# A change to a kernel

A Trainium2 kernel in raw Bass. Each change is traced through the code before it is run; then its result is given, and at the end why.

## The inputs

From the reference program:

~~~python
kernel_name = 'mk_xattn_seq_d2_seqx_r8_d2b663'
~~~

The reference program's inputs, by name, type and shape:

~~~text
x: float32 [32, 128, 128]
ctx_1024: float32 [32, 128, 128]
itok_BxS_0_255: int32 [32, 128]
mask_BxS2_if1: int32 [32, 128]
L0_xattn_Wq: float32 [128, 128]
L0_xattn_bq: float32 [128]
L0_xattn_Wk: float32 [128, 128]
L0_xattn_bk: float32 [128]
L0_xattn_Wv: float32 [128, 128]
L0_xattn_bv: float32 [128]
L0_xattn_Wo: float32 [128, 128]
L0_xattn_bo: float32 [128]
L0_xattn_ln_gamma: float32 [128]
L0_xattn_ln_beta: float32 [128]
L1_xattn_gamma_q: float32 [128]
L1_xattn_gamma_kv: float32 [128]
L1_xattn_Wq: float32 [128, 128]
L1_xattn_Wk: float32 [128, 128]
L1_xattn_Wv: float32 [128, 128]
L1_xattn_Wo: float32 [128, 128]
~~~

## The kernel

This version passes the check below. Parts that the changes do not touch are left out, as marked.

~~~python
from contextlib import ExitStack
import concourse.bass as bass
from concourse import mybir
ALU = mybir.AluOpType
ACT = mybir.ActivationFunctionType
AX = mybir.AxisListType
F32 = mybir.dt.float32
BF16 = mybir.dt.bfloat16
I32 = mybir.dt.int32
LN_EPS = 1e-5
RMS_EPS = 1.1920929e-07
DEN_EPS = 1e-6
MASKED = -1e9
GROUP = 4
UNROLL = 2 * GROUP
TERMS = 6
Q_RUNS = ((0, 3), (3, 2), (5, 1))
K_RUNS = ((0, 3), (3, 2), (5, 1))
class Step:
    def __init__(self, base, it=None):
        self.base, self.it = base, it
        self.s = base % GROUP
    def b(self, lag):
        return Count(self.base + lag, UNROLL, self.it)
    def g(self, lag):
        return Count(self.base // GROUP + lag, UNROLL // GROUP, self.it)
class Count:
    def __init__(self, first, stride, it):
        self.first, self.stride, self.it = first, stride, it
    def within(self, n):
        return 0 <= self.first < n
    def value(self, times=1, plus=0):
        v = self.first * times + plus
        if self.it is None:
            return max(v, 0)
        assert v > 0
        return v + self.it * (self.stride * times)
    def half(self):
        return Count(self.first // 2, self.stride // 2, self.it)
def xattn_kernel(nc, x, xT_in, ctx, cT_in, idx, mask, w_qk, w_rest, cols_in, rows_in, out):
    B, S, D = x.shape
    H = 16
    HD = D // H
    T = H // 2
    NG = B // GROUP
    GT = GROUP * S
    E_ROWS = TERMS * HD
    MASK_ROW = 2 * E_ROWS
    M_ROW = MASK_ROW + 1
    A_ROWS = MASK_ROW + 1
    B_ROWS = M_ROW + 2
    CH = 4
    SCALE = float(HD) ** -0.5
    FLOOR_SCALE = DEN_EPS * HD
    SETUP_OPS = 14
    P = 128
    assert S == P and D == P and NG >= 8 and NG % 2 == 0
    es = ExitStack()
    with es:
        def sb(name, shape, dt=F32):
            return es.enter_context(nc.sbuf_tensor(name, shape, dt))
        def sem(name):
            return es.enter_context(nc.semaphore(name))
        def sems(name, n):
            return [sem(f"{name}{i}") for i in range(n)]
        q_scr = [nc.dram_tensor(f"q_scr{i}", [TERMS, D, GT], BF16).ap() for i in range(2)]
        k_scr = [nc.dram_tensor(f"k_scr{i}", [TERMS, D, GT], BF16).ap() for i in range(2)]
# ... lines 68 to 103 left out
        m_hi = sb("m_hi", [H, P], BF16)
        m_lo = sb("m_lo", [H, P], BF16)
        probs = [sb(f"probs{i}", [P, CH, 4 * P]) for i in range(2)]
        pvs = sb("pvs", [P, 2, P])
        rden = sb("rden", [P, T, 2])
        on = sb("on", [P, P])
        onT = sb("onT", [P, P])
        xb = [sb(f"xb{i}", [P, P]) for i in range(2)]
        y = sb("y", [P, P])
        bn = sb("bn", [P, 6])
# ... lines 114 to 116 left out
        rstd = sb("rstd", [P, 1])
        nmr = sb("nmr", [P, 1])
        zero = sb("zero", [P, 1])
        t1 = sb("t1", [P, P])
# ... lines 121 to 125 left out
        floor = sb("floor", [P, 1])
        x1T = sb("x1T", [P, P])
        q1 = sb("q1", [P, P])
        prodk = sb("prodk", [P, 3 * H, HD])
        s48 = sb("s48", [P, 3 * H])
        w48 = sb("w48", [P, 3, H])
        den = sb("den", [P, H])
        denm = sb("denm", [P, H])
        rec = sb("rec", [P, H])
        wn = sb("wn", [P, 3, H])
        prodv = sb("prodv", [P, 3, P])
        o1a = sb("o1a", [P, P])
        o1 = sb("o1", [P, P])
        o1T = sb("o1T", [P, P])
        def bank(name):
            return es.enter_context(nc.psum_tensor(name, [P, 512], F32))
        ps_a = [bank("ps_a0"), bank("ps_a1")]
        ps_b = [bank("ps_b0"), bank("ps_b1")]
        ps_tok = bank("ps_tok")
        ps_prep = bank("ps_prep")
        ps_l1 = bank("ps_l1")
# ... lines 147 to 161 left out
        a_ps, a_max, mT_ps, m_hi_ok, m_lo_ok, m_stacked = [sem(n) for n in ("a_ps", "a_max", "mT_ps", "m_hi_ok", "m_lo_ok", "m_stacked")]
        b_ps, exp_ok, pv_ps, pvs_ok = sem("b_ps"), sem("exp_ok"), sem("pv_ps"), sem("pvs_ok")
        tok_ps, rden_ok, on_ok, onT_ps, onT_ok, wo_ps = [sem(n) for n in ("tok_ps", "rden_ok", "on_ok", "onT_ps", "onT_ok", "wo_ps")]
        xb_ok, y_ok, bn_ok, mv_ok, ve_ok, nmu_ok, rstd_ok, nmr_ok, t1_ok, t2_ok, x1_ok = [sem(n) for n in (
            "xb_ok", "y_ok", "bn_ok", "mv_ok", "ve_ok", "nmu_ok", "rstd_ok", "nmr_ok", "t1_ok", "t2_ok", "x1_ok")]
        xssq_ok, floor_ok, o1a_ok = sem("xssq_ok"), sem("floor_ok"), sem("o1a_ok")
        x1T_ps, x1T_ok, q1_ps, q1_ok = sem("x1T_ps"), sem("x1T_ok"), sem("q1_ps"), sem("q1_ok")
        selk_ps, prodk_ok, s48_ok, w48_ok, den_ok, denm_ok, rec_ok, wn_ok = [sem(n) for n in (
            "selk_ps", "prodk_ok", "s48_ok", "w48_ok", "den_ok", "denm_ok", "rec_ok", "wn_ok")]
        selv_ps, prodv_ok, o1_ok, o1T_ps, o1T_ok, wo1_ps, out_ok = [sem(n) for n in (
            "selv_ps", "prodv_ok", "o1_ok", "o1T_ps", "o1T_ok", "wo1_ps", "out_ok")]
        out_stored = sems("out_stored", 2)
        FIRST, LOOP, LAST = -2 * GROUP, UNROLL, B + GROUP
        LOOPS = (B - 2 * GROUP - LOOP) // UNROLL
        def run(eng, step):
            for n in range(FIRST, LOOP):
                step(Step(n))
            with eng.Fori(0, LOOPS) as it:
                for s in range(UNROLL):
                    step(Step(LOOP + s, it))
            for n in range(LOOP + LOOPS * UNROLL, LAST):
                step(Step(n))
        def rows_of(tensor, g):
            at = g.value(GROUP)
            part = tensor[at:at + GROUP] if g.it is None else tensor[bass.ds(at, GROUP)]
            return part.rearrange("b s d -> s b d")
        def columns_of(tensor, g):
            at = g.value(GT)
            return tensor[:, at:at + GT] if g.it is None else tensor[:, bass.ds(at, GT)]
        def bcast_of(tensor, g):
            at = g.value(GT)
            flat = tensor.rearrange("(a b) s -> a (b s)", a=1)
            part = flat[:, at:at + GT] if g.it is None else flat[:, bass.ds(at, GT)]
            return part.to_broadcast([P, GT])
# ... lines 196 to 199 left out
            def write_scratch(scr, parts, runs, repeat, done):
                for i, (t0, n) in enumerate(runs):
                    src = parts[:, i:i + 1, :].to_broadcast([P, n, GT]) if repeat else parts[:, 0:n, :]
                    sp.dma_start(scr[t0:t0 + n].rearrange("t r n -> r t n"), src).then_inc(done, 16)
            def head_rows(scr, e):
                return scr[:, HD * T * e:HD * T * (e + 1), :].rearrange("t (d a) n -> t d (a n)", a=T)
            def load_group(g, p):
                sp.dma_start(xT[p][:, :], columns_of(xT_in, g)).then_inc(x_in[p], 16)
                sp.dma_start(cTk[p][:, :], columns_of(cT_in, g)).then_inc(ck_in[p], 16)
                sp.dma_start(maskb[p][:, :], bcast_of(mask, g)).then_inc(mask_in[p], 16)
            def load_context(g, p):
                sp.dma_start(cg[p][:, :, :], rows_of(ctx, g)).then_inc(c_in[p], 16)
# ... lines 212 to 285 left out
        def _(pool):
            setup = [0]
            def alone(ins):
                ins.then_inc(pool_setup, 1)
                setup[0] += 1
                pool.wait_ge(pool_setup, setup[0])
# ... lines 292 to 309 left out
            def power(dst, base, n, ok):
                return pool.tensor_tensor(dst, base, m_half[:, 0:n], ALU.pow).then_inc(ok, 1)
            def step(st):
# ... lines 313 to 322 left out
                if s == 2 and hot:
                    pool.wait_ge(idx_in[hot_g.first % 2], hot_g.half().value(16, 16))
                    pool.wait_ge(selv_ps, hot_g.value(GROUP, -GROUP))
                b = st.b(0)
                if b.within(B):
# ... lines 328 to 330 left out
                    if b.first == 0:
                        pool.wait_ge(c0_ok, 1)
                    pool.wait_ge(y_ok, b.value(plus=-1))
                    pool.tensor_tensor(xb[b.first % 2][:, :], xres[g.first % 2][:, s, :], c0[:, :], ALU.add).then_inc(xb_ok, 1)
                b = st.b(-3)
                if b.within(B):
                    pool.wait_ge(prodv_ok, b.value(plus=1))
                    pool.tensor_tensor(o1a[:, :], prodv[:, 0, :], prodv[:, 1, :], ALU.add).then_inc(o1a_ok, 1)
                    pool.wait_ge(o1a_ok, b.value(plus=1))
                    pool.wait_ge(o1T_ps, b.value())
                    pool.tensor_tensor(o1[:, :], o1a[:, :], prodv[:, 2, :], ALU.add).then_inc(o1_ok, 1)
                if hot:
                    p, j = hot_g.first % 2, (0 if s == 2 else 1)
                    hot_j = pool.tensor_scalar(onehot[p][:, j, :], idxb[p][:, :], pos[:, j:j + 1], None, ALU.is_equal)
                    if j == 1:
                        hot_j.then_inc(onehot_ok, 1)
                g = st.g(1)
                p = g.first % 2
                if s == 0 and g.within(NG):
                    pool.wait_ge(cssq_ok, g.value(GROUP, GROUP))
                    pool.tensor_tensor(cms[:, :], cssq[p][:, :], eps[:, 0:GROUP], ALU.add).then_inc(cms_ok, 1)
                    pool.wait_ge(cms_ok, g.value(plus=1))
                    pool.wait_ge(kv1_ok, g.value(GROUP, -GROUP))
                    power(crs[p][:, :], cms[:, :], GROUP, crs_ok)
                g = st.g(2)
                if s == 1 and g.within(NG):
                    pool.wait_ge(q_mid, g.value(plus=1))
                    pool.tensor_tensor(q3[:, 2, :], rq[:, :], q3[:, 1, :], ALU.subtract).then_inc(q_lo, 1)
                if s == 3 and g.within(NG):
                    pool.wait_ge(k_hi, g.value(plus=1))
# ... lines 361 to 363 left out
                if b.within(B):
                    pool.wait_ge(xssq_ok, b.value(plus=1))
                    pool.wait_ge(denm_ok, b.value())
                    pool.tensor_tensor(floor[:, :], xssq[:, :], eps[:, GROUP:GROUP + 1], ALU.add).then_inc(floor_ok, 1)
                b = st.b(-1)
                if b.within(B):
                    pool.wait_ge(mv_ok, b.value(plus=1))
                    pool.tensor_tensor(ve[:, :], mv[:, 1:2], eps[:, GROUP + 1:GROUP + 2], ALU.add).then_inc(ve_ok, 1)
                    pool.wait_ge(nmr_ok, b.value())
                    pool.tensor_tensor(nmu[:, :], zero[:, :], mv[:, 0:1], ALU.subtract).then_inc(nmu_ok, 1)
                    pool.wait_ge(ve_ok, b.value(plus=1))
                    pool.wait_ge(t1_ok, b.value())
                    power(rstd[:, :], ve[:, :], 1, rstd_ok)
                    pool.wait_ge(nmu_ok, b.value(plus=1))
                    pool.wait_ge(rstd_ok, b.value(plus=1))
                    pool.tensor_tensor(nmr[:, :], nmu[:, :], rstd[:, :], ALU.mult).then_inc(nmr_ok, 1)
                g = st.g(2)
# ... lines 381 to 385 left out
        def _(pe):
            pe.wait_ge(wqk_in, 16)
            def step(st):
                s = st.s
                cur, ahead, after = st.b(0), st.b(2), st.b(-1)
                def scores_kq(c):
                    if not cur.within(B):
                        return
                    p, at = (cur.first // GROUP) % 2, s * S
                    if c == 0:
                        pe.wait_ge(m_stacked, cur.value(32, 32))
                    pe.wait_ge(exp_ok, cur.value(4, c - 1))
                    for i in range(2):
                        t = 2 * c + i
                        last = nc.tensor.matmul(ps_b[c % 2][:, 2 * P * i:2 * P * (i + 1)],
                                                kst[p][0:B_ROWS, t, at:at + S],
                                                qst[p][0:B_ROWS, t, :, at:at + S], start=True, stop=True)
                    last.then_inc(b_ps, 1)
                def scores_qk(c):
                    if not ahead.within(B):
                        return
                    p, at = (ahead.first // GROUP) % 2, (ahead.first % GROUP) * S
                    if c == 0 and ahead.it is None and ahead.first == 0:
                        pe.wait_ge(ones_in, 16 * 4)
                        pe.wait_ge(pool_setup, SETUP_OPS)
                        pe.wait_ge(wt_ok, 1)
                    if c == 0 and at == 0:
                        gh = st.g(1).half()
                        pe.wait_ge(q_stacked[p], gh.value(32, 32))
                        pe.wait_ge(k_stacked[p], gh.value(48, 48))
                    if c == 0:
                        pe.wait_ge(m_hi_ok, ahead.value())
                        pe.wait_ge(m_lo_ok, ahead.value())
                    else:
                        pe.wait_ge(a_max, ahead.value(4, 0 if c == 1 else c - 1))
                    for h in range(4 * c, 4 * c + 4):
                        t, e = h // 2, h % 2
                        last = nc.tensor.matmul(ps_a[c % 2][:, (h % 4) * P:(h % 4 + 1) * P],
                                                qst[p][0:A_ROWS, t, e, at:at + S],
                                                kst[p][0:A_ROWS, t, at:at + S], start=True, stop=True)
                    last.then_inc(a_ps, 1)
                def max_rows():
                    if ahead.within(B):
                        pe.wait_ge(a_max, ahead.value(4, 4))
                        nc.tensor.matmul(ps_a[0][0:H, 0:P], negmax[:, :], ident[:, :], start=True, stop=True).then_inc(mT_ps, 1)
                def values():
                    if not cur.within(B):
                        return
                    pe.wait_ge(v_ok, cur.value(plus=1))
                    if cur.it is None and cur.first == 0:
                        pe.wait_ge(c0_ok, 1)
                    pe.wait_ge(y_ok, cur.value())
                    for half in range(2):
                        pe.wait_ge(exp_ok, cur.value(4, 2 * half + 2))
                        for e in range(2):
                            for j in range(4):
                                h = 8 * half + 2 * j + e
                                last = nc.tensor.matmul(ps_tok[32 * j:32 * j + 32, P * half:P * (half + 1)],
                                                        vpad[cur.first % 2][:, h, :],
                                                        probs[cur.first % 2][:, h // 4, (h % 4) * P:(h % 4 + 1) * P],
                                                        start=(e == 0), stop=(e == 1))
                    last.then_inc(pv_ps, 1)
                def to_tokens():
                    if after.within(B):
                        pe.wait_ge(pvs_ok, after.value(plus=1))
                        for half in range(2):
                            last = nc.tensor.transpose(ps_tok[:, P * half:P * (half + 1)], pvs[:, half, :], ident[:, :])
                        last.then_inc(tok_ps, 1)
                def to_features():
                    if after.within(B):
                        pe.wait_ge(on_ok, after.value(plus=1))
                        nc.tensor.transpose(ps_tok[:, 0:P], on[:, :], ident[:, :]).then_inc(onT_ps, 1)
                def out_proj0():
                    if after.within(B):
                        pe.wait_ge(onT_ok, after.value(plus=1))
                        nc.tensor.matmul(ps_tok[:, 0:P], onT[:, :], woT, start=True, stop=True).then_inc(wo_ps, 1)
                def l1_transpose():
                    b = st.b(-2)
                    if b.within(B):
                        pe.wait_ge(x1_ok, b.value(plus=1))
                        pe.wait_ge(out_ok, b.value(plus=-1))
                        nc.tensor.transpose(ps_l1[:, 0:P], x1[b.first % 4][:, :], ident[:, :]).then_inc(x1T_ps, 1)
                def l1_query():
                    b = st.b(-2)
                    if b.within(B):
                        pe.wait_ge(x1T_ok, b.value(plus=1))
                        nc.tensor.matmul(ps_l1[:, 0:P], x1T[:, :], wq1T, start=True, stop=True).then_inc(q1_ps, 1)
                def select(which, done):
                    b = st.b(-2 - which)
                    if not b.within(B):
                        return
                    i = b.first % GROUP
                    if which == 0:
                        if i == 0:
                            pe.wait_ge(onehot_ok, st.g(0).value(plus=1))
                            pe.wait_ge(onehot2_ok, st.g(0).value(plus=1))
                        pe.wait_ge(prodv_ok, b.value())
                        pe.wait_ge(kv1_ok, b.value(plus=1))
                    else:
                        pe.wait_ge(prodk_ok, b.value(plus=1))
                    for j in range(3):
                        last = nc.tensor.matmul(ps_sel[:, P * j:P * (j + 1)],
                                                onehot[(b.first // GROUP) % 2][:, j, i * S:(i + 1) * S],
                                                kv1[b.first % 4][:, P * which:P * (which + 1)], start=True, stop=True)
                    last.then_inc(done, 1)
                def l1_out_transpose():
                    b = st.b(-3)
                    if b.within(B):
                        pe.wait_ge(o1_ok, b.value(plus=1))
                        if st.b(-2).within(B):
                            pe.wait_ge(q1_ok, st.b(-2).value(plus=1))
                        else:
                            pe.wait_ge(out_ok, b.value())
                        nc.tensor.transpose(ps_l1[:, 0:P], o1[:, :], ident[:, :]).then_inc(o1T_ps, 1)
                def l1_out_proj():
                    b = st.b(-3)
                    if b.within(B):
                        pe.wait_ge(o1T_ok, b.value(plus=1))
                        nc.tensor.matmul(ps_l1[:, 0:P], o1T[:, :], wo1T, start=True, stop=True).then_inc(wo1_ps, 1)
                def project_ctx():
                    b = st.b(1)
                    if not b.within(B):
                        return
                    i, p = b.first % GROUP, (b.first // GROUP) % 2
                    gb = Step(st.base - 1, st.it).g(2)
                    if s == 1 and gb.within(NG):
                        pe.wait_ge(q_r, gb.value(plus=1))
                    elif s == 2 and gb.within(NG):
                        pe.wait_ge(k_f, gb.value(plus=1))
                    else:
                        pe.wait_ge(kv1_ok, b.value())
                    if i == 0:
                        gh = Count(b.first // GROUP, UNROLL // GROUP, b.it).half()
                        pe.wait_ge(cv_in[p], gh.value(16, 16))
                    nc.tensor.matmul(ps_prep[:, 0:3 * P], cTv[p][:, i * S:(i + 1) * S],
                                     wrest[:, 0:3, :], start=True, stop=True).then_inc(vkv_ps, 1)
                def group_piece():
                    g = st.g(2)
                    if s > 1 or not g.within(NG):
                        return
                    p = g.first % 2
                    if st.b(1).within(B):
                        pe.wait_ge(kv1_ok, st.b(1).value(plus=1))
                    early = st.it is None and st.base < 0
                    k_bank = ps_l1 if early else ps_prep
                    if s == 0:
                        pe.wait_ge(x_in[p], g.half().value(16, 16))
                        pe.wait_ge(q_r, g.value())
                        nc.tensor.matmul(ps_prep[:, :], wqk[:, 0, :], xT[p][:, :], start=True, stop=True).then_inc(q_ps, 1)
                    else:
                        pe.wait_ge(ck_in[p], g.half().value(16, 16))
                        pe.wait_ge(k_f, g.value())
                        nc.tensor.matmul(k_bank[:, :], wqk[:, 1, :], cTk[p][:, :], start=True, stop=True).then_inc(k_ps, 1)
                if st.it is None and st.base == -1:
                    pe.wait_ge(bv_ok, 1)
                    nc.tensor.matmul(ps_tok[:, 0:P], bv_rep[:, :], woT, start=True, stop=True).then_inc(c0_ps, 1)
                scores_kq(0)
                select(1, selv_ps)
                to_tokens()
                scores_qk(0)
                scores_kq(1)
                scores_qk(1)
                l1_transpose()
                scores_kq(2)
                to_features()
                select(0, selk_ps)
                scores_qk(2)
                l1_query()
                scores_kq(3)
                scores_qk(3)
                out_proj0()
                l1_out_transpose()
                project_ctx()
                l1_out_proj()
                values()
                max_rows()
                group_piece()
            run(pe, step)
        @block.scalar
        def _(act):
            with nc.allow_non_contiguous_dma("five numbers a partition, once"):
                act.dma_start(cols[:, :], cols_in).then_inc(vec_in, 16)
            act.wait_ge(vec_in, 16)
            act.activation(bv_rep[:, :], cols[:, 2:3].to_broadcast([P, P]), ACT.Copy).then_inc(bv_ok, 1)
            def scale_weights():
                act.wait_ge(wrest_in, 16)
                kv = wrest[:, 1:3, :].rearrange("p a n -> p (a n)")
                act.activation(kv, kv, ACT.Copy, scale=cols[:, 4:5])
                act.activation(wq1T, wq1T, ACT.Copy, scale=cols[:, 3:4]).then_inc(wt_ok, 1)
            def step(st):
# ... lines 576 to 578 left out
                def exps(c):
                    if cur.within(B):
                        act.wait_ge(b_ps, cur.value(4, c + 1))
                        if c == 0:
                            act.wait_ge(pv_ps, cur.value(plus=-1))
                        act.activation(probs[cur.first % 2][:, c, :], ps_b[c % 2][:, :], ACT.Exp, scale=SCALE).then_inc(exp_ok, 1)
                if st.it is None and st.base == FIRST + 3:
                    scale_weights()
                exps(0)
                exps(1)
                b = st.b(-2)
                if b.within(B):
                    act.wait_ge(x1T_ps, b.value(plus=1))
                    act.wait_ge(q1_ps, b.value())
                    act.activation(x1T[:, :], ps_l1[:, 0:P], ACT.Copy).then_inc(x1T_ok, 1)
                b = st.b(-1)
                if b.within(B):
                    act.wait_ge(onT_ps, b.value(plus=1))
                    act.wait_ge(wo_ps, b.value())
                    act.activation(onT[:, :], ps_tok[:, 0:P], ACT.Copy).then_inc(onT_ok, 1)
                exps(2)
                b = st.b(-2)
                if b.within(B):
                    act.wait_ge(x1_ok, b.value(plus=1))
                    act.wait_ge(floor_ok, b.value())
                    act.wait_ge(xssq_ok, b.value())
                    act.activation(sq_x[:, :], x1[b.first % 4][:, :], ACT.Square, scale=(FLOOR_SCALE / D) ** 0.5, accum_out=xssq[:, :]).then_inc(xssq_ok, 1)
                if s == 1 and g2.within(NG):
                    act.wait_ge(q_r, g2.value(plus=1))
                    act.activation(q3[:, 1, :], rq[:, :], ACT.Copy).then_inc(q_mid, 1)
                b = st.b(-2)
                if b.within(B):
                    act.wait_ge(q1_ps, b.value(plus=1))
                    act.wait_ge(prodk_ok, b.value())
                    act.activation(q1[:, :], ps_l1[:, 0:P], ACT.Copy).then_inc(q1_ok, 1)
                exps(3)
                if s == 3 and g2.within(NG):
                    act.wait_ge(k_r, g2.value(plus=1))
                    act.activation(k3[:, 1, :], rk[:, :], ACT.Copy).then_inc(k_mid, 1)
                if s == 2 and g2.within(NG):
                    act.wait_ge(k_f, g2.value(plus=1))
                    act.wait_ge(k_written, g2.value(48))
                    act.activation(k3[:, 0, :], kf[:, :], ACT.Copy).then_inc(k_hi, 1)
                b = st.b(-3)
                if b.within(B):
                    act.wait_ge(o1T_ps, b.value(plus=1))
                    act.wait_ge(wo1_ps, b.value())
                    act.activation(o1T[:, :], ps_l1[:, 0:P], ACT.Copy).then_inc(o1T_ok, 1)
                b = st.b(1)
                if b.within(B):
                    if b.it is None and b.first == 0:
                        act.wait_ge(vpad_ok, 1)
                    act.wait_ge(vkv_ps, b.value(plus=1))
                    act.wait_ge(pv_ps, b.value(plus=-1))
                    v = vpad[b.first % 2][:, :, :].rearrange("p (t e) c -> p t e c", e=2)
                    src = ps_prep[:, 0:P].rearrange("p (t e d) -> p t e d", e=2, d=HD)
                    act.activation(v[:, :, 0, 0:HD], src[:, :, 0, :], ACT.Copy)
                    act.activation(v[:, :, 1, HD:2 * HD], src[:, :, 1, :], ACT.Copy).then_inc(v_ok, 1)
                b = st.b(1)
                if b.within(B):
                    gb = Count(b.first // GROUP, UNROLL // GROUP, b.it)
                    act.wait_ge(crs_ok, gb.value(plus=1))
                    act.wait_ge(selv_ps, b.value(plus=-3))
                    act.activation(kv1[b.first % 4][:, :], ps_prep[:, P:3 * P], ACT.Copy,
                                   scale=crs[gb.first % 2][:, b.first % GROUP:b.first % GROUP + 1]).then_inc(kv1_ok, 1)
                b = st.b(2 * GROUP - 1)
                if b.within(B):
                    gb = Count(b.first // GROUP, UNROLL // GROUP, b.it)
                    p, i = gb.first % 2, b.first % GROUP
                    if i == 0:
                        act.wait_ge(c_in[p], gb.half().value(16, 16))
                        act.wait_ge(cms_ok, gb.value(plus=-1))
                    act.wait_ge(cssq_ok, b.value())
                    act.activation(sq_c[:, :], cg[p][:, i, :], ACT.Square, scale=float(D) ** -0.5, accum_out=cssq[p][:, i:i + 1]).then_inc(cssq_ok, 1)
                if cur.within(B):
                    act.wait_ge(pv_ps, cur.value(plus=1))
                    act.wait_ge(tok_ps, cur.value())
                    act.activation(pvs[:, :, :].rearrange("p a n -> p (a n)"), ps_tok[:, 0:2 * P], ACT.Copy).then_inc(pvs_ok, 1)
                b = st.b(2)
                if b.within(B):
                    act.wait_ge(mT_ps, b.value(plus=1))
                    act.wait_ge(m_stacked, b.value(32))
                    act.activation(m_hi[:, :], ps_a[0][0:H, 0:P], ACT.Copy).then_inc(m_hi_ok, 1)
                b = st.b(-1)
                if b.within(B):
                    act.wait_ge(rstd_ok, b.value(plus=1))
                    act.wait_ge(nmr_ok, b.value(plus=1))
                    act.wait_ge(t2_ok, b.value())
                    act.activation(t1[:, :], y[:, :], ACT.Identity, bias=nmr[:, :], scale=rstd[:, :]).then_inc(t1_ok, 1)
                if s == 0 and g2.within(NG):
                    act.wait_ge(q_ps, g2.value(plus=1))
                    act.wait_ge(q_written, g2.value(48))
                    act.activation(q3[:, 0, :], ps_prep[:, :], ACT.Identity, bias=cols[:, 0:1]).then_inc(q_hi, 1)
            run(act, step)
        @block.vector
        def _(dve):
            nc.vector.memset(qst[0][0:2 * E_ROWS, :, :, :].rearrange("p t e n -> p (t e n)").bitcast(F32), 0.0).then_inc(qst_zero, 1)
            dve.wait_ge(vec_in, 16)
            def step(st):
# ... lines 678 to 684 left out
                def maxima(c):
                    if ahead.within(B):
                        dve.wait_ge(a_ps, ahead.value(4, c + 1))
                        if c == 0:
                            dve.wait_ge(mT_ps, ahead.value())
                        nc.vector.tensor_reduce(negmax[:, 4 * c:4 * c + 4], ps_a[c % 2][:, :].rearrange("p (h k) -> p h k", h=4),
                                                AX.X, ALU.max, negate=True).then_inc(a_max, 1)
                def max_low():
                    if ahead.within(B):
                        dve.wait_ge(m_hi_ok, ahead.value(plus=1))
                        dve.wait_ge(m_stacked, ahead.value(32))
                        nc.vector.tensor_tensor(m_lo[:, :], ps_a[0][0:H, 0:P], m_hi[:, :], ALU.subtract).then_inc(m_lo_ok, 1)
                c = st.b(-3)
                if c.within(B):
                    dve.wait_ge(wn_ok, c.value(plus=1))
                    dve.wait_ge(selv_ps, c.value(plus=1))
                    dve.wait_ge(o1_ok, c.value())
                    nc.vector.tensor_tensor(prodv[:, :, :].rearrange("p j (h d) -> p (j h) d", d=HD),
                                            ps_sel[:, 0:3 * P].rearrange("p (c d) -> p c d", d=HD),
                                            wn[:, :, :].rearrange("p j h -> p (j h)")[:, :, None].to_broadcast([P, 3 * H, HD]),
                                            ALU.mult).then_inc(prodv_ok, 1)
                a = st.b(-1)
                if a.within(B):
                    pair = ps_tok[:, 0:2 * P].rearrange("p (t c) -> p t c", c=32)
                    dve.wait_ge(tok_ps, a.value(plus=1))
                    nc.vector.reciprocal(rden[:, :, :], pair[:, :, 16:32:HD]).then_inc(rden_ok, 1)
                    dve.wait_ge(rden_ok, a.value(plus=1))
                    dve.wait_ge(onT_ps, a.value())
                    nc.vector.tensor_tensor(on[:, :].rearrange("p (t e d) -> p t e d", e=2, d=HD),
                                            pair[:, :, 0:16].rearrange("p t (e d) -> p t e d", d=HD),
                                            rden[:, :, :, None].to_broadcast([P, T, 2, HD]), ALU.mult).then_inc(on_ok, 1)
                maxima(0)
                maxima(1)
                if s == 1 and g2.within(NG):
                    dve.wait_ge(q_hi, g2.value(plus=1))
                    dve.wait_ge(q_lo, g2.value())
                    nc.vector.scalar_tensor_tensor(out=rq[:, :], in0=ps_prep[:, :], scalar=cols[:, 0:1],
                                                   in1=q3[:, 0, :], op0=ALU.add, op1=ALU.subtract).then_inc(q_r, 1)
                if s == 2 and g2.within(NG):
                    dve.wait_ge(k_ps, g2.value(plus=1))
                    dve.wait_ge(keep_ok, g2.value(plus=1))
                    dve.wait_ge(k_r, g2.value())
                    k_bank = ps_l1 if st.it is None and st.base < 0 else ps_prep
                    nc.vector.scalar_tensor_tensor(out=kf[:, :], in0=k_bank[:, :], scalar=cols[:, 1:2],
                                                   in1=keep[:, :], op0=ALU.add, op1=ALU.mult).then_inc(k_f, 1)
                maxima(2)
                if s == 1 and g2.within(NG):
                    dve.wait_ge(mask_in[g2.first % 2], g2.half().value(16, 16))
                    nc.vector.tensor_scalar(keep[:, :], maskb[g2.first % 2][:, :], 0.0, None, ALU.not_equal).then_inc(keep_ok, 1)
                if s == 2 and g2.within(NG):
                    g1 = st.g(1)
                    if g1.first >= 0:
                        dve.wait_ge(k_stacked[g1.first % 2], g1.half().value(48, 48))
                    nc.vector.tensor_scalar(mrow[0:1, :], maskb[g2.first % 2][0:1, :], 0.0, MASKED / SCALE, ALU.is_equal, ALU.mult).then_inc(mrow_ok, 1)
                g = st.g(1)
                if s == 3 and g.within(NG):
                    if g.first == 0:
                        dve.wait_ge(pool_setup, SETUP_OPS)
                    dve.wait_ge(idx_in[g.first % 2], g.half().value(16, 16))
                    dve.wait_ge(selv_ps, g.value(GROUP, -GROUP))
                    nc.vector.tensor_scalar(onehot[g.first % 2][:, 2, :], idxb[g.first % 2][:, :], pos[:, 2:3], None, ALU.is_equal).then_inc(onehot2_ok, 1)
                maxima(3)
                if a.within(B):
                    dve.wait_ge(wo_ps, a.value(plus=1))
                    dve.wait_ge(xb_ok, a.value(plus=1))
                    dve.wait_ge(t1_ok, a.value())
                    nc.vector.tensor_tensor(y[:, :], ps_tok[:, 0:P], xb[a.first % 2][:, :], ALU.add).then_inc(y_ok, 1)
                if a.within(B):
                    dve.wait_ge(y_ok, a.value(plus=1))
                    nc.vector.bn_stats(bn[:, :], y[:, :]).then_inc(bn_ok, 1)
                    dve.wait_ge(bn_ok, a.value(plus=1))
                    dve.wait_ge(nmu_ok, a.value())
                b = st.b(-2)
                if b.within(B):
                    dve.wait_ge(selk_ps, b.value(plus=1))
                    dve.wait_ge(q1_ok, b.value(plus=1))
                    nc.vector.tensor_tensor(prodk[:, :, :].rearrange("p (j h) d -> p j (h d)", j=3),
                                            ps_sel[:, 0:3 * P].rearrange("p (j n) -> p j n", j=3),
                                            q1[:, None, :].to_broadcast([P, 3, P]), ALU.mult).then_inc(prodk_ok, 1)
                if a.within(B):
                    nc.vector.bn_aggr(mv[:, :], bn[:, :]).then_inc(mv_ok, 1)
                if b.within(B):
                    dve.wait_ge(prodk_ok, b.value(plus=1))
                    nc.vector.tensor_reduce(s48[:, :], prodk[:, :, :], AX.X, ALU.add).then_inc(s48_ok, 1)
                c = st.b(-3)
                if c.within(B):
                    gc = Count(c.first // GROUP, UNROLL // GROUP, c.it)
                    dve.wait_ge(wo1_ps, c.value(plus=1))
                    if c.first % GROUP == 0:
                        dve.wait_ge(out_stored[gc.first % 2], gc.half().value(16))
                    nc.vector.tensor_tensor(outg[gc.first % 2][:, c.first % GROUP, :], ps_l1[:, 0:P],
                                            x1[c.first % 4][:, :], ALU.add).then_inc(out_ok, 1)
                if b.within(B):
                    dve.wait_ge(s48_ok, b.value(plus=1))
                    nc.vector.scalar_tensor_tensor(out=w48[:, :, :].rearrange("p j h -> p (j h)"), in0=s48[:, :], scalar=0.0,
                                                   in1=s48[:, :], op0=ALU.max, op1=ALU.mult).then_inc(w48_ok, 1)
                    dve.wait_ge(w48_ok, b.value(plus=1))
                    nc.vector.tensor_reduce(den[:, :], w48[:, :, :].rearrange("p j h -> p h j"), AX.X, ALU.add).then_inc(den_ok, 1)
                if b.within(B):
                    dve.wait_ge(den_ok, b.value(plus=1))
                    dve.wait_ge(floor_ok, b.value(plus=1))
                    nc.vector.tensor_scalar(denm[:, :], den[:, :], floor[:, :], None, ALU.max).then_inc(denm_ok, 1)
                    dve.wait_ge(denm_ok, b.value(plus=1))
                    nc.vector.reciprocal(rec[:, :], denm[:, :]).then_inc(rec_ok, 1)
                    dve.wait_ge(rec_ok, b.value(plus=1))
                    nc.vector.tensor_tensor(wn[:, :, :], w48[:, :, :], rec[:, None, :].to_broadcast([P, 3, H]), ALU.mult).then_inc(wn_ok, 1)
                max_low()
            run(dve, step)
_WEIGHTS = ('L0_xattn_Wv', 'L1_xattn_Wk', 'L1_xattn_Wv', 'L0_xattn_Wo', 'L1_xattn_Wq', 'L1_xattn_Wo')
_COLS = ('L0_xattn_bv', 'L1_xattn_gamma_q', 'L1_xattn_gamma_kv')
_ROWS = ('L0_xattn_bo', 'L0_xattn_ln_gamma', 'L0_xattn_ln_beta')
def kernel(**inputs):
# ... lines 797 to 803 left out
    def heads(w):
        return w.reshape(8, 2, D // 16, -1).transpose(1, 2, 0, 3).reshape(D, -1)
# ... lines 806 to 819 left out
    for name, v in laid_out.items():
        v = _np.ascontiguousarray(v)
        arrays[f"in_{name}_dram"] = v
        args.append(nc.dram_tensor(f"in_{name}_dram", v.shape, _mybir.dt.from_np(v.dtype), kind="ExternalInput").ap())
    args.append(nc.dram_tensor("out_0_dram", shape, _mybir.dt.float32, kind="ExternalOutput").ap())
# ... lines 825 to 828 left out
~~~

## The check

Each version is built for the chip and then run in the instruction-level simulator with its race detector on. The run must end, and the outputs must be finite and agree with the reference within bounds. A version can fail by a data race, a semaphore race, a deadlock, NaN or inf, wrong values, a read of memory that it has not written, or a refusal by the build. The simulator fills memory that was never written with NaN and refuses most reads of bytes that still belong to an earlier tile. The race detector takes semaphore waits and drains, with what follows from them, as order. Queue order serves between TensorE's matmuls and transposes, except in the row-tile case below; on another engine it does not order a compute instruction's write after an earlier compute instruction's read, whatever the distance. It also counts as data races, when nothing orders them, two engines on one PSUM bank and 32-partition quadrant, reads included; two matmuls from different row tiles of one tiling mode into one bank and quadrant; and two Pool instructions in which different Q7 cores both read or both write the same 16 partitions, the cores being counted from each operand's start partition. A wait on an engine's compute instruction covers its earlier compute instructions. Most reads of SBUF or PSUM bytes last written under another tensor's name are refused, padding included.

## Change 1, to the kernel above

~~~diff
--- before.py
+++ after.py
@@ -332,13 +332,6 @@
                         pool.wait_ge(c0_ok, 1)
                     pool.wait_ge(y_ok, b.value(plus=-1))
                     pool.tensor_tensor(xb[b.first % 2][:, :], xres[g.first % 2][:, s, :], c0[:, :], ALU.add).then_inc(xb_ok, 1)
-                b = st.b(-3)
-                if b.within(B):
-                    pool.wait_ge(prodv_ok, b.value(plus=1))
-                    pool.tensor_tensor(o1a[:, :], prodv[:, 0, :], prodv[:, 1, :], ALU.add).then_inc(o1a_ok, 1)
-                    pool.wait_ge(o1a_ok, b.value(plus=1))
-                    pool.wait_ge(o1T_ps, b.value())
-                    pool.tensor_tensor(o1[:, :], o1a[:, :], prodv[:, 2, :], ALU.add).then_inc(o1_ok, 1)
                 if hot:
                     p, j = hot_g.first % 2, (0 if s == 2 else 1)
                     hot_j = pool.tensor_scalar(onehot[p][:, j, :], idxb[p][:, :], pos[:, j:j + 1], None, ALU.is_equal)
@@ -346,7 +339,7 @@
                         hot_j.then_inc(onehot_ok, 1)
                 g = st.g(1)
                 p = g.first % 2
-                if s == 0 and g.within(NG):
+                if s == 1 and g.within(NG):
                     pool.wait_ge(cssq_ok, g.value(GROUP, GROUP))
                     pool.tensor_tensor(cms[:, :], cssq[p][:, :], eps[:, 0:GROUP], ALU.add).then_inc(cms_ok, 1)
                     pool.wait_ge(cms_ok, g.value(plus=1))
@@ -365,6 +358,13 @@
                     pool.wait_ge(xssq_ok, b.value(plus=1))
                     pool.wait_ge(denm_ok, b.value())
                     pool.tensor_tensor(floor[:, :], xssq[:, :], eps[:, GROUP:GROUP + 1], ALU.add).then_inc(floor_ok, 1)
+                b = st.b(-3)
+                if b.within(B):
+                    pool.wait_ge(prodv_ok, b.value(plus=1))
+                    pool.tensor_tensor(o1a[:, :], prodv[:, 0, :], prodv[:, 1, :], ALU.add).then_inc(o1a_ok, 1)
+                    pool.wait_ge(o1a_ok, b.value(plus=1))
+                    pool.wait_ge(o1T_ps, b.value())
+                    pool.tensor_tensor(o1[:, :], o1a[:, :], prodv[:, 2, :], ALU.add).then_inc(o1_ok, 1)
                 b = st.b(-1)
                 if b.within(B):
                     pool.wait_ge(mv_ok, b.value(plus=1))
@@ -540,24 +540,24 @@
                     pe.wait_ge(bv_ok, 1)
                     nc.tensor.matmul(ps_tok[:, 0:P], bv_rep[:, :], woT, start=True, stop=True).then_inc(c0_ps, 1)
                 scores_kq(0)
-                select(1, selv_ps)
                 to_tokens()
                 scores_qk(0)
                 scores_kq(1)
                 scores_qk(1)
+                select(1, selv_ps)
+                to_features()
                 l1_transpose()
                 scores_kq(2)
-                to_features()
-                select(0, selk_ps)
+                out_proj0()
                 scores_qk(2)
                 l1_query()
                 scores_kq(3)
+                select(0, selk_ps)
                 scores_qk(3)
-                out_proj0()
                 l1_out_transpose()
+                values()
                 project_ctx()
                 l1_out_proj()
-                values()
                 max_rows()
                 group_piece()
             run(pe, step)
@@ -586,16 +586,16 @@
                     scale_weights()
                 exps(0)
                 exps(1)
+                b = st.b(-1)
+                if b.within(B):
+                    act.wait_ge(onT_ps, b.value(plus=1))
+                    act.wait_ge(wo_ps, b.value())
+                    act.activation(onT[:, :], ps_tok[:, 0:P], ACT.Copy).then_inc(onT_ok, 1)
                 b = st.b(-2)
                 if b.within(B):
                     act.wait_ge(x1T_ps, b.value(plus=1))
                     act.wait_ge(q1_ps, b.value())
                     act.activation(x1T[:, :], ps_l1[:, 0:P], ACT.Copy).then_inc(x1T_ok, 1)
-                b = st.b(-1)
-                if b.within(B):
-                    act.wait_ge(onT_ps, b.value(plus=1))
-                    act.wait_ge(wo_ps, b.value())
-                    act.activation(onT[:, :], ps_tok[:, 0:P], ACT.Copy).then_inc(onT_ok, 1)
                 exps(2)
                 b = st.b(-2)
                 if b.within(B):
@@ -603,14 +603,14 @@
                     act.wait_ge(floor_ok, b.value())
                     act.wait_ge(xssq_ok, b.value())
                     act.activation(sq_x[:, :], x1[b.first % 4][:, :], ACT.Square, scale=(FLOOR_SCALE / D) ** 0.5, accum_out=xssq[:, :]).then_inc(xssq_ok, 1)
+                b = st.b(-2)
+                if b.within(B):
+                    act.wait_ge(q1_ps, b.value(plus=1))
+                    act.wait_ge(prodk_ok, b.value())
+                    act.activation(q1[:, :], ps_l1[:, 0:P], ACT.Copy).then_inc(q1_ok, 1)
                 if s == 1 and g2.within(NG):
                     act.wait_ge(q_r, g2.value(plus=1))
                     act.activation(q3[:, 1, :], rq[:, :], ACT.Copy).then_inc(q_mid, 1)
-                b = st.b(-2)
-                if b.within(B):
-                    act.wait_ge(q1_ps, b.value(plus=1))
-                    act.wait_ge(prodk_ok, b.value())
-                    act.activation(q1[:, :], ps_l1[:, 0:P], ACT.Copy).then_inc(q1_ok, 1)
                 exps(3)
                 if s == 3 and g2.within(NG):
                     act.wait_ge(k_r, g2.value(plus=1))
@@ -624,6 +624,16 @@
                     act.wait_ge(o1T_ps, b.value(plus=1))
                     act.wait_ge(wo1_ps, b.value())
                     act.activation(o1T[:, :], ps_l1[:, 0:P], ACT.Copy).then_inc(o1T_ok, 1)
+                if cur.within(B):
+                    act.wait_ge(pv_ps, cur.value(plus=1))
+                    act.wait_ge(tok_ps, cur.value())
+                    act.activation(pvs[:, :, :].rearrange("p a n -> p (a n)"), ps_tok[:, 0:2 * P], ACT.Copy).then_inc(pvs_ok, 1)
+                b = st.b(-1)
+                if b.within(B):
+                    act.wait_ge(rstd_ok, b.value(plus=1))
+                    act.wait_ge(nmr_ok, b.value(plus=1))
+                    act.wait_ge(t2_ok, b.value())
+                    act.activation(t1[:, :], y[:, :], ACT.Identity, bias=nmr[:, :], scale=rstd[:, :]).then_inc(t1_ok, 1)
                 b = st.b(1)
                 if b.within(B):
                     if b.it is None and b.first == 0:
@@ -641,6 +651,11 @@
                     act.wait_ge(selv_ps, b.value(plus=-3))
                     act.activation(kv1[b.first % 4][:, :], ps_prep[:, P:3 * P], ACT.Copy,
                                    scale=crs[gb.first % 2][:, b.first % GROUP:b.first % GROUP + 1]).then_inc(kv1_ok, 1)
+                b = st.b(2)
+                if b.within(B):
+                    act.wait_ge(mT_ps, b.value(plus=1))
+                    act.wait_ge(m_stacked, b.value(32))
+                    act.activation(m_hi[:, :], ps_a[0][0:H, 0:P], ACT.Copy).then_inc(m_hi_ok, 1)
                 b = st.b(2 * GROUP - 1)
                 if b.within(B):
                     gb = Count(b.first // GROUP, UNROLL // GROUP, b.it)
@@ -650,21 +665,6 @@
                         act.wait_ge(cms_ok, gb.value(plus=-1))
                     act.wait_ge(cssq_ok, b.value())
                     act.activation(sq_c[:, :], cg[p][:, i, :], ACT.Square, scale=float(D) ** -0.5, accum_out=cssq[p][:, i:i + 1]).then_inc(cssq_ok, 1)
-                if cur.within(B):
-                    act.wait_ge(pv_ps, cur.value(plus=1))
-                    act.wait_ge(tok_ps, cur.value())
-                    act.activation(pvs[:, :, :].rearrange("p a n -> p (a n)"), ps_tok[:, 0:2 * P], ACT.Copy).then_inc(pvs_ok, 1)
-                b = st.b(2)
-                if b.within(B):
-                    act.wait_ge(mT_ps, b.value(plus=1))
-                    act.wait_ge(m_stacked, b.value(32))
-                    act.activation(m_hi[:, :], ps_a[0][0:H, 0:P], ACT.Copy).then_inc(m_hi_ok, 1)
-                b = st.b(-1)
-                if b.within(B):
-                    act.wait_ge(rstd_ok, b.value(plus=1))
-                    act.wait_ge(nmr_ok, b.value(plus=1))
-                    act.wait_ge(t2_ok, b.value())
-                    act.activation(t1[:, :], y[:, :], ACT.Identity, bias=nmr[:, :], scale=rstd[:, :]).then_inc(t1_ok, 1)
                 if s == 0 and g2.within(NG):
                     act.wait_ge(q_ps, g2.value(plus=1))
                     act.wait_ge(q_written, g2.value(48))
@@ -694,7 +694,36 @@
                         dve.wait_ge(m_hi_ok, ahead.value(plus=1))
                         dve.wait_ge(m_stacked, ahead.value(32))
                         nc.vector.tensor_tensor(m_lo[:, :], ps_a[0][0:H, 0:P], m_hi[:, :], ALU.subtract).then_inc(m_lo_ok, 1)
-                c = st.b(-3)
+                a, b, c = st.b(-1), st.b(-2), st.b(-3)
+                pair = ps_tok[:, 0:2 * P].rearrange("p (t c) -> p t c", c=32)
+                if c.within(B):
+                    dve.wait_ge(s48_ok, c.value(plus=1))
+                    nc.vector.scalar_tensor_tensor(out=w48[:, :, :].rearrange("p j h -> p (j h)"), in0=s48[:, :], scalar=0.0,
+                                                   in1=s48[:, :], op0=ALU.max, op1=ALU.mult).then_inc(w48_ok, 1)
+                maxima(0)
+                if c.within(B):
+                    dve.wait_ge(w48_ok, c.value(plus=1))
+                    nc.vector.tensor_reduce(den[:, :], w48[:, :, :].rearrange("p j h -> p h j"), AX.X, ALU.add).then_inc(den_ok, 1)
+                if a.within(B):
+                    dve.wait_ge(tok_ps, a.value(plus=1))
+                    nc.vector.reciprocal(rden[:, :, :], pair[:, :, 16:32:HD]).then_inc(rden_ok, 1)
+                if c.within(B):
+                    dve.wait_ge(den_ok, c.value(plus=1))
+                    dve.wait_ge(floor_ok, c.value(plus=1))
+                    nc.vector.tensor_scalar(denm[:, :], den[:, :], floor[:, :], None, ALU.max).then_inc(denm_ok, 1)
+                if a.within(B):
+                    dve.wait_ge(rden_ok, a.value(plus=1))
+                    dve.wait_ge(onT_ps, a.value())
+                    nc.vector.tensor_tensor(on[:, :].rearrange("p (t e d) -> p t e d", e=2, d=HD),
+                                            pair[:, :, 0:16].rearrange("p t (e d) -> p t e d", d=HD),
+                                            rden[:, :, :, None].to_broadcast([P, T, 2, HD]), ALU.mult).then_inc(on_ok, 1)
+                if c.within(B):
+                    dve.wait_ge(denm_ok, c.value(plus=1))
+                    nc.vector.reciprocal(rec[:, :], denm[:, :]).then_inc(rec_ok, 1)
+                maxima(1)
+                if c.within(B):
+                    dve.wait_ge(rec_ok, c.value(plus=1))
+                    nc.vector.tensor_tensor(wn[:, :, :], w48[:, :, :], rec[:, None, :].to_broadcast([P, 3, H]), ALU.mult).then_inc(wn_ok, 1)
                 if c.within(B):
                     dve.wait_ge(wn_ok, c.value(plus=1))
                     dve.wait_ge(selv_ps, c.value(plus=1))
@@ -703,18 +732,6 @@
                                             ps_sel[:, 0:3 * P].rearrange("p (c d) -> p c d", d=HD),
                                             wn[:, :, :].rearrange("p j h -> p (j h)")[:, :, None].to_broadcast([P, 3 * H, HD]),
                                             ALU.mult).then_inc(prodv_ok, 1)
-                a = st.b(-1)
-                if a.within(B):
-                    pair = ps_tok[:, 0:2 * P].rearrange("p (t c) -> p t c", c=32)
-                    dve.wait_ge(tok_ps, a.value(plus=1))
-                    nc.vector.reciprocal(rden[:, :, :], pair[:, :, 16:32:HD]).then_inc(rden_ok, 1)
-                    dve.wait_ge(rden_ok, a.value(plus=1))
-                    dve.wait_ge(onT_ps, a.value())
-                    nc.vector.tensor_tensor(on[:, :].rearrange("p (t e d) -> p t e d", e=2, d=HD),
-                                            pair[:, :, 0:16].rearrange("p t (e d) -> p t e d", d=HD),
-                                            rden[:, :, :, None].to_broadcast([P, T, 2, HD]), ALU.mult).then_inc(on_ok, 1)
-                maxima(0)
-                maxima(1)
                 if s == 1 and g2.within(NG):
                     dve.wait_ge(q_hi, g2.value(plus=1))
                     dve.wait_ge(q_lo, g2.value())
@@ -727,7 +744,15 @@
                     k_bank = ps_l1 if st.it is None and st.base < 0 else ps_prep
                     nc.vector.scalar_tensor_tensor(out=kf[:, :], in0=k_bank[:, :], scalar=cols[:, 1:2],
                                                    in1=keep[:, :], op0=ALU.add, op1=ALU.mult).then_inc(k_f, 1)
+                if a.within(B):
+                    dve.wait_ge(wo_ps, a.value(plus=1))
+                    dve.wait_ge(xb_ok, a.value(plus=1))
+                    dve.wait_ge(t1_ok, a.value())
+                    nc.vector.tensor_tensor(y[:, :], ps_tok[:, 0:P], xb[a.first % 2][:, :], ALU.add).then_inc(y_ok, 1)
                 maxima(2)
+                if a.within(B):
+                    dve.wait_ge(y_ok, a.value(plus=1))
+                    nc.vector.bn_stats(bn[:, :], y[:, :]).then_inc(bn_ok, 1)
                 if s == 1 and g2.within(NG):
                     dve.wait_ge(mask_in[g2.first % 2], g2.half().value(16, 16))
                     nc.vector.tensor_scalar(keep[:, :], maskb[g2.first % 2][:, :], 0.0, None, ALU.not_equal).then_inc(keep_ok, 1)
@@ -743,18 +768,9 @@
                     dve.wait_ge(idx_in[g.first % 2], g.half().value(16, 16))
                     dve.wait_ge(selv_ps, g.value(GROUP, -GROUP))
                     nc.vector.tensor_scalar(onehot[g.first % 2][:, 2, :], idxb[g.first % 2][:, :], pos[:, 2:3], None, ALU.is_equal).then_inc(onehot2_ok, 1)
-                maxima(3)
                 if a.within(B):
-                    dve.wait_ge(wo_ps, a.value(plus=1))
-                    dve.wait_ge(xb_ok, a.value(plus=1))
-                    dve.wait_ge(t1_ok, a.value())
-                    nc.vector.tensor_tensor(y[:, :], ps_tok[:, 0:P], xb[a.first % 2][:, :], ALU.add).then_inc(y_ok, 1)
-                if a.within(B):
-                    dve.wait_ge(y_ok, a.value(plus=1))
-                    nc.vector.bn_stats(bn[:, :], y[:, :]).then_inc(bn_ok, 1)
                     dve.wait_ge(bn_ok, a.value(plus=1))
                     dve.wait_ge(nmu_ok, a.value())
-                b = st.b(-2)
                 if b.within(B):
                     dve.wait_ge(selk_ps, b.value(plus=1))
                     dve.wait_ge(q1_ok, b.value(plus=1))
@@ -763,10 +779,10 @@
                                             q1[:, None, :].to_broadcast([P, 3, P]), ALU.mult).then_inc(prodk_ok, 1)
                 if a.within(B):
                     nc.vector.bn_aggr(mv[:, :], bn[:, :]).then_inc(mv_ok, 1)
+                maxima(3)
                 if b.within(B):
                     dve.wait_ge(prodk_ok, b.value(plus=1))
                     nc.vector.tensor_reduce(s48[:, :], prodk[:, :, :], AX.X, ALU.add).then_inc(s48_ok, 1)
-                c = st.b(-3)
                 if c.within(B):
                     gc = Count(c.first // GROUP, UNROLL // GROUP, c.it)
                     dve.wait_ge(wo1_ps, c.value(plus=1))
@@ -774,20 +790,6 @@
                         dve.wait_ge(out_stored[gc.first % 2], gc.half().value(16))
                     nc.vector.tensor_tensor(outg[gc.first % 2][:, c.first % GROUP, :], ps_l1[:, 0:P],
                                             x1[c.first % 4][:, :], ALU.add).then_inc(out_ok, 1)
-                if b.within(B):
-                    dve.wait_ge(s48_ok, b.value(plus=1))
-                    nc.vector.scalar_tensor_tensor(out=w48[:, :, :].rearrange("p j h -> p (j h)"), in0=s48[:, :], scalar=0.0,
-                                                   in1=s48[:, :], op0=ALU.max, op1=ALU.mult).then_inc(w48_ok, 1)
-                    dve.wait_ge(w48_ok, b.value(plus=1))
-                    nc.vector.tensor_reduce(den[:, :], w48[:, :, :].rearrange("p j h -> p h j"), AX.X, ALU.add).then_inc(den_ok, 1)
-                if b.within(B):
-                    dve.wait_ge(den_ok, b.value(plus=1))
-                    dve.wait_ge(floor_ok, b.value(plus=1))
-                    nc.vector.tensor_scalar(denm[:, :], den[:, :], floor[:, :], None, ALU.max).then_inc(denm_ok, 1)
-                    dve.wait_ge(denm_ok, b.value(plus=1))
-                    nc.vector.reciprocal(rec[:, :], denm[:, :]).then_inc(rec_ok, 1)
-                    dve.wait_ge(rec_ok, b.value(plus=1))
-                    nc.vector.tensor_tensor(wn[:, :, :], w48[:, :, :], rec[:, None, :].to_broadcast([P, 3, H]), ALU.mult).then_inc(wn_ok, 1)
                 max_low()
             run(dve, step)
 _WEIGHTS = ('L0_xattn_Wv', 'L1_xattn_Wk', 'L1_xattn_Wv', 'L0_xattn_Wo', 'L1_xattn_Wq', 'L1_xattn_Wo')
~~~

### Trace

1. The diff in order.
 - Pool: the `o1a`/`o1` block moves behind `floor`, and `cms`/`crs` moves from s==0 to s==1.
 - TensorE: `select(1)` goes behind `scores_qk(1)`, `to_features` before `l1_transpose`, `out_proj0` before `scores_qk(2)`, `select(0)` before `scores_qk(3)`, `values` before `project_ctx`. Banks are ps_sel, ps_tok, ps_l1, ps_prep.
 - ScalarE: `onT` goes before `x1T`, `q1` before `q_mid`, `pvs` and `t1` before the vpad copies, `m_hi` before `cssq`.
 - VectorE: w48, den, denm, rec, wn move one step later (c = n-3) and mix with maxima(0), rden, on, maxima(1); `prodv` goes behind `wn`; `y` goes before maxima(2), `bn_stats` behind it; maxima(3) goes behind `bn_aggr`.
 No name, shape or operand is new. Lines are left out (kernel, step), among them SP's waits and Pool's x1 block; nothing is guessed about them.

2. Pool `cms`. Does s==1 still meet both ends? At n=4G+1 it waits cssq_ok >= 4(G+2), through batch 4G+7, which ScalarE squares at step 4G. At s==0 it would have needed the same step's cssq, which now sits behind `t1`, itself behind Pool; the move avoids that cycle. First trip: n=-3, cssq_ok >= 4, batch 3 squared at n=-4. The consumer `kv1` for batch 4G+4 runs at n=4G+3 and waits crs_ok >= G+2, produced at 4G+1. Batch 0 at n=-1 waits crs_ok >= 1, from n=-3.

3. Reuse around `cms`. ScalarE at n=4G+1 writes cssq[G%2] for group G+2 after `cms_ok` >= G+1, so group G has been read. The new cms write follows the old power read: the awaited cssq comes after ScalarE's `kv1` of group G, which waited crs_ok. For group 1: cssq of batch 7 (n=0) follows kv1 of batch 0 (n=-1). crs[(G+1)%2] is guarded by kv1_ok >= 4G.

4. Delayed weight chain on VectorE. Is s48 overwritten before w48 reads it? At step n, w48 for n-3 waits s48_ok >= n-2, den waits w48_ok, and s48 for n-2 is written later. den is rewritten after `denm_ok` was awaited by rec, and denm after rec_ok was awaited by wn. w48 is rewritten after prodv awaited wn_ok. wn is rewritten after prodv of n-4: bn_stats in step n-1 waited y_ok, later in the queue than that prodv, and select(0) waited prodv_ok too. prodk is rewritten after w48 awaited s48_ok. Each reuse has a wait.

5. floor and denm. Pool's floor for n-2 waits `denm_ok` >= n-2, batch n-3, now computed in step n. denm for n-3 waits floor_ok >= n-2, Pool's step n-1. At n=3: denm(0) needs floor(0) from step 2; floor(1) then needs denm(0). No cycle. xssq for n-2 waits floor_ok >= n-2, also earlier.

6. ps_sel. select(1) for n-3 waits prodk_ok >= n-2, last step's prodk. prodv waits selv_ps >= n-2. select(0) for n-2 waits `prodv_ok` >= n-2, this step's prodv, and prodk waits selk_ps >= n-1. The bank strictly alternates. kv1[(n+1)%4] shares a slot with n-3 and ScalarE waits selv_ps >= n-2, so the later select(1) is still covered. At s==2 Pool waits selv_ps >= 4G, batch 4G-1, which is this step's select(1). What precedes it on TensorE is m_stacked, pvs_ok, m_hi_ok, m_lo_ok, exp_ok 4n and a_max 4(n+2), none from Pool this step.

7. ps_tok. Chain: values, pvs (pv_ps), to_tokens (pvs_ok), rden and on (tok_ps), to_features (on_ok), onT (onT_ps), out_proj0 (onT_ok), y (wo_ps), values (`y_ok` >= n). Every engine change is a wait, so no two engines share the bank unordered. The c0 matmul at -1 is followed by c0_ok before values(0).

8. ps_l1 and ps_prep. l1_transpose waits out_ok >= n-3, batch n-4, added in step n-1; then x1T_ok, q1_ok, o1T_ok guard the next three writes. project_ctx waits kv1_ok, or q_r at s==1, or k_f at s==2, and group_piece waits kv1_ok >= n+2. These stay in place. The early k_bank use ends at step -2 with k_f, before l1 starts at step 2.

9. Deadlock walk of a middle step n.
 - TensorE runs kq(0), to_tokens, qk(0), kq(1), qk(1), select(1) on earlier results.
 - VectorE then passes maxima(0), on, maxima(1) and prodv (o1_ok >= n-3, last step).
 - ScalarE passes exps(1), onT; TensorE passes l1_transpose (x1_ok, its producer is in left-out lines), kq(2), out_proj0; VectorE passes y.
 - ScalarE does x1T, exps(2), xssq, then q1 after l1_query. qk(2) needs only maxima(1), since a_max is 4(n+2)+1 at least, kq(3) only exps(1), select(0) only prodv. qk(3) needs maxima(1)'s count plus nothing later.
 - prodk and bn_aggr follow, then maxima(3).
 - Pool passes floor (xssq), o1 (prodv), rstd, nmr. l1_out_transpose follows o1 and q1.
 - ScalarE passes exps(3), o1T, pvs (values needs y and exps(3)), t1 (nmr), then vpad after project_ctx.
 - max_rows needs maxima(3); m_hi, max_low end the step.

10. Correction to step 9: c-1=2 gives qk(3) a_max >= 4(n+2)+2, met by maxima(1), and qk(2) asks 4(n+2)+1, met by maxima(0). The conclusion stands. At s==1, ScalarE's q_mid needs q_r, which follows prodv on VectorE; Pool's q_lo then comes before floor and o1, with no ScalarE item behind o1 needed. At s==3 k_mid waits k_r, whose line is left out, and o1 moved behind that region rather than ahead of it.

11. Other reuse on the same engine. bn is rewritten at n after bn_aggr of step n-1: the rden_ok wait covers it, even at step 2. mv keeps `nmu_ok` before bn_aggr. rden is rewritten after on_ok reached TensorE before tok_ps. y is rewritten after t1_ok >= n-1 and bn_ok. o1a is rewritten after prodv_ok, whose prodv waited o1_ok. Pool's ve follows mv_ok, whose y waited t1_ok and so rstd_ok.

12. Tail. At n=B+2, c=B-1 runs the full weight chain with floor_ok = B from step B+1; l1_out_transpose takes its else branch, out_ok >= B-1, met at step B+1. The loop reaches B+3, so the extra delay drains.

13. Weighing: no fault follows from the printed lines. The riskiest access is the delayed denm read of floor against Pool's next floor write, closed by `pool.wait_ge(denm_ok, b.value())`; next is the ps_sel alternation, closed by the prodv_ok and prodk_ok waits. What remains is the left-out SP and Pool lines. The forecast is a pass.

Verdict before the run: it passes the check (chance of passing: 90 in 100).

### Result

The version passed the check.

## Why change 1 passed

A near version deadlocked:

~~~text
DeadlockException: Deadlock detected!
simulate(): machine quiescent with 7 timeline(s) still parked — deadlock:
  Core 0: PE waits for PL, PL waits for ACT, ACT waits for PE.
  The program has branches, so an instruction said to be still to come may never run.
  Core 0: PE is stuck at I-1638 (EventSemaphore, just before kernel.py:499): o1_ok (Sem198) is 1 and must be >= 2. PL I-579 (TensorTensor, kernel.py:367) would add 1, but comes 7 instructions after I-568, where PL is stuck; 22 more instructions would add to it.
[cut]
~~~

From that version to this one:

~~~diff
--- before.py
+++ after.py
@@ -340,5 +340,5 @@
                 g = st.g(1)
                 p = g.first % 2
-                if s == 0 and g.within(NG):
+                if s == 1 and g.within(NG):
                     pool.wait_ge(cssq_ok, g.value(GROUP, GROUP))
                     pool.tensor_tensor(cms[:, :], cssq[p][:, :], eps[:, 0:GROUP], ALU.add).then_inc(cms_ok, 1)
~~~

The tightest place is the Pool wait `pool.wait_ge(cssq_ok, g.value(GROUP, GROUP))`, kept safe by `if s == 1 and g.within(NG):`, the only line that differs in the near version.

With s == 0, step 4 waits for cssq_ok >= 12. Batch 11 is squared by ScalarE in step 4 itself, behind `o1T`, `pvs`, `t1` and the vpad copies. `o1T` needs `l1_out_transpose()`, and `pvs` needs `values()`, which TensorE issues after it. `l1_out_transpose()` waits for o1_ok >= 2, and the change put `o1` behind the Pool wait. The message shows this ring: PE short of o1_ok (1, needs 2), PL stuck ahead of the instruction that would add it, ACT waiting for PE. PL's stuck wait is likely cssq_ok, and ACT's likely o1T_ps, which comes ahead of its wait for pv_ps. Step 0 escapes because neither `o1` nor `t1` is active yet.

With s == 1, step 5 asks for the same 12, which ScalarE can reach in step 4 without that Pool block. The consumer, `kv1` of batch 8 in step 7, waits for crs_ok >= 3, so one step later is early enough.

The old kernel could use s == 0 because `o1` preceded the Pool wait, and `cssq` preceded both `pvs` and `t1` on ScalarE. The rule, a wait whose producer sits behind the waiter, comes from the code and the message.

On a chip. No chip run of this version is shown, and a pass in the simulator leaves that open.

The trace in hindsight. The forecast was right. Step 2 decided it: it recounts correctly (4(G+2), batch 4G+7, step 4G, deadline 4G+3) and names a cycle at s==0. It gives only the `t1` route; the message shows the `o1` route through TensorE, which step 2 did not name.

Step 9 is false in "qk(2) needs only maxima(1)": the count 4(n+2)+1 is met by maxima(0), as step 10 corrects.

Step 6 is incomplete in its list of what precedes select(1) at s==2: there `at == 0`, so `scores_qk(0)` also waits for `q_stacked` and `k_stacked`. Step 6 on s==2 also rested on the left-out definition of hot_g. Step 9 on x1_ok and step 10 on k_r rested on left-out lines too. The pass settles these doubts for the simulator. Step 13 ranked the floor and ps_sel accesses as riskiest, while the near run points to the cssq_ok wait.

To carry over. When blocks are reordered across in-order queues, take each wait for a result of the same step, list what its producer now sits behind, and check whether any of that needs something queued after the wait. Start at the first step where every block involved is active, and check the consumer's deadline before delaying the wait.
